# A change to a kernel

A Trainium2 kernel in raw Bass. Each change is traced through the code before it is run; then its result is given, and at the end why.

## The inputs

From the reference program:

~~~python
kernel_name = 'mk_adj_ffn_d2_adj_r2_6a599c'
~~~

The reference program's inputs, by name, type and shape:

~~~text
x: float32 [128, 128, 128]
adj: int32 [128, 128, 128]
L0_gnn_W: float32 [128, 128]
L0_gnn_a_1: float32 [128, 1]
L0_gnn_a_2: float32 [128, 1]
L0_gnn_a_12: float32 [128, 128]
L0_gnn_W_1: float32 [128, 128]
L0_gnn_W_2: float32 [128, 128]
L0_ffn_gate_w: float32 [128, 8]
L0_ffn_gate_b: float32 [8]
L0_ffn_w1: float32 [8, 128, 512]
L0_ffn_b1: float32 [8, 512]
L0_ffn_w2: float32 [8, 512, 128]
L0_ffn_b2: float32 [8, 128]
L1_gnn_W: float32 [128, 128]
L1_gnn_a: float32 [2, 128]
L1_gnn_bias: float32 [128]
L1_ffn_W_gat: float32 [128, 16]
L1_ffn_att_src: float32 [4, 4]
L1_ffn_att_dst: float32 [4, 4]
L1_ffn_b_gat: float32 [16]
L1_ffn_ln_gamma: float32 [16]
L1_ffn_ln_beta: float32 [16]
L1_ffn_W1: float32 [4, 128, 256]
L1_ffn_b1: float32 [4, 256]
L1_ffn_W2: float32 [4, 256, 128]
L1_ffn_b2: float32 [4, 128]
L1_ffn_edge_index: int32 [2, 524288]
~~~

## The kernel

This version passes the check below. Parts that the changes do not touch are left out, as marked.

~~~python
import math
from contextlib import ExitStack
import concourse.bass as bass
from concourse import mybir
ALU = mybir.AluOpType
ACT = mybir.ActivationFunctionType
F32 = mybir.dt.float32
BF16 = mybir.dt.bfloat16
I32 = mybir.dt.int32
U32 = mybir.dt.uint32
AX_X = mybir.AxisListType.X
P = 128
GRAPHS = NODES = FEAT = 128
PER = 4
GROUPS = GRAPHS // PER
WIDE = PER * FEAT
EPS = 1e-5
SLOPE = 0.2
# ... lines 19 to 45 left out
UNIT = 4
# ... lines 47 to 60 left out
def ge(engine, semaphore, value):
    if isinstance(value, int) and value <= 0:
        return
    engine.wait_ge(semaphore, value)
def across(ap, n):
    return bass.AP(ap.tensor, 0, [[0, P], [1, n]])
def live(n, total=GROUPS):
    return not isinstance(n, int) or 0 <= n < total
# ... lines 69 to 80 left out
    def __init__(self, sem, tag, stats, scratch, rstd, shift, before=None):
# ... lines 82 to 102 left out
        act.activation(self.scratch[:, 1, :], self.scratch[:, 2, :], ACT.Sqrt).then_inc(self.rooted, 1)
    def dve_behind_root(self, dve):
        s, t = self.scratch, self.stats
        dve.wait_ge(self.rooted, self.turn + 1)
        dve.reciprocal(self.rstd[:, :], s[:, 1, :]).then_inc(self.made, 1)
        dve.tensor_tensor(s[:, 0, :], t[:, :, 1], t[:, :, 4], ALU.add).then_inc(self.made, 1)
        dve.wait_ge(self.made, self.steps + 7)
        dve.scalar_tensor_tensor(self.shift[:, :], s[:, 0, :], -0.5, self.rstd[:, :], ALU.mult, ALU.mult).then_inc(self.done, 1)
class SumNorm:
    def __init__(self, sem, stats, mean, scratch, rstd, shift, squares, before=None):
        if before is None:
            self.made, self.rooted, self.done = (sem(f"norm_{n}_x0") for n in ("step", "root", "done"))
        else:
            self.made, self.rooted, self.done = before.made, before.rooted, before.done
        self.turn = 0 if before is None else before.turn + 1
        self.steps = 6 * self.turn
        self.stats, self.mean, self.scratch, self.rstd, self.shift, self.squares = stats, mean, scratch, rstd, shift, squares
    def dve_before_root(self, dve):
        s, t = self.scratch, self.stats
        last = t[:, -PER:, :]
        spread, sq = s[:, 0, 0:PER], s[:, 0, PER:2 * PER]
        dve.tensor_tensor(spread, last[:, :, 1], last[:, :, 4], ALU.subtract).then_inc(self.made, 1)
        dve.wait_ge(self.made, self.steps + 1)
        dve.scalar_tensor_tensor(sq, spread, 0.25 * FEAT, spread, ALU.mult, ALU.mult).then_inc(self.made, 1)
        dve.wait_ge(self.made, self.steps + 2)
        dve.tensor_tensor(sq, sq, last[:, :, 2], ALU.add).then_inc(self.made, 1)
        dve.wait_ge(self.made, self.steps + 3)
        dve.tensor_tensor(last[:, :, 0], sq, last[:, :, 5], ALU.add).then_inc(self.made, 1)
        dve.wait_ge(self.made, self.steps + 4)
        dve.wait_ge(self.squares, (self.turn + 1) * (t.shape[1] // PER - 1))
        dve.tensor_scalar(s[:, 2, :], t[:, :, 0], 1.0 / FEAT, EPS, ALU.mult, ALU.add).then_inc(self.made, 1)
    def act_root(self, act):
        act.wait_ge(self.made, self.steps + 5)
        act.activation(self.scratch[:, 1, :], self.scratch[:, 2, :], ACT.Sqrt).then_inc(self.rooted, 1)
    def dve_behind_root(self, dve):
        dve.wait_ge(self.rooted, self.turn + 1)
        dve.reciprocal(self.rstd[:, :], self.scratch[:, 1, :]).then_inc(self.made, 1)
        dve.wait_ge(self.made, self.steps + 6)
        dve.tensor_tensor(self.shift[:, :], self.mean, self.rstd[:, :], ALU.mult).then_inc(self.done, 1)
class Attention:
    def __init__(self, sem, layer, x, masked, stats, rstd, shift, ident, w, view, small, banks, masked_s, key_made):
        def s(name):
            return sem(f"g{layer}_{name}")
        self.first = layer == 0
        self.x, self.masked, self.stats, self.rstd, self.shift, self.ident, self.w = x, masked, stats, rstd, shift, ident, w
        self.sides = 2 if self.first else 1
        self.feat, self.featT = view(0, 2, PER, FEAT), view(1024, 2, PER, NODES)
        self.deep = 3 if self.first else 4
        self.columns = self.sides * FEAT + 1
        self.right = view(2048, self.deep, PER, self.columns)
        self.near = slice((self.sides - 1) * FEAT, self.columns)
        self.queries = view(5136, 2, PER, NODES)
        self.low, self.score = view(6160, PER, NODES), view(6672, 2, PER, NODES)
# ... lines 156 to 161 stand in the diff
        self.b_right = banks[:, 2:2 + self.sides, :].rearrange("p b i -> p (b i)").rearrange("p (v s i) -> p v s i", v=PER, s=self.sides)
        self.normed, self.turned, self.featT_s, self.asked, self.queries_s, self.righted, self.right_s = map(
            s, ("normed", "turned", "featT", "asked", "queries", "righted", "right"))
        self.scored, self.low_s, self.score_s, self.below_s, self.exped, self.probs_turned, self.probsT_s, self.out_s = map(
            s, ("scored", "low", "score", "below", "exped", "probs_turned", "probsT", "out"))
# ... lines 167 to 172 stand in the diff
                act.wait_ge(self.probs_turned, n + 1)
                ge(act, self.out_s, n)
                act.activation(self.probsT[:, :, :], self.b_probsT[:, :, :], ACT.Copy).then_inc(self.probsT_s, 1)
            if live(b):
                act.wait_ge(self.scored, b + 1)
                ge(act, self.score_s, b)
                act.activation(self.low[:, :, :], self.b_score[:, :, :], ACT.Copy, scale=SLOPE).then_inc(self.low_s, 1)
            if live(a):
                act.wait_ge(self.turned, a + 1)
                ge(act, self.scored, a - 1)
                act.activation(self.featT[:, (u + 3) % 2, :, :], self.b_featT[:, :, :], ACT.Copy).then_inc(self.featT_s, 1)
            if live(f):
                ge(act, self.turned, f - 1)
                normalise(act, self.feat[:, (u + 4) % 2, :, :], self.x, self.rstd, self.shift, f).then_inc(self.normed, 1)
            if live(b):
                act.wait_ge(self.below_s, b + 1)
                ge(act, self.probs_turned, b - 1)
                for v in range(PER):
                    last = act.activation(self.probs[:, (u + 2) % 2, v, :], self.score[:, (u + 2) % 2, v, :], ACT.Exp,
                                          bias=self.below[:, (u + 2) % 2, v:v + 1])
                last.then_inc(self.exped, 1)
    def pe_step(self, pe, n, u):
            w = self.w
            b, a = n + 2, n + 3
            if live(n):
                pe.wait_ge(self.exped, n + 1)
                ge(pe, self.probsT_s, n)
                for v in range(PER):
                    last = pe.transpose(self.b_probsT[:, v, :], self.probs[:, u % 2, v, :], self.ident)
                last.then_inc(self.probs_turned, 1)
            if live(b):
                f = self.featT[:, (u + 2) % 2, :, :]
                ge(pe, self.score_s, b)
                pe.matmul(self.b_score[:, :, :], w["fill"], self.masked[:, bass.ds(b * PER, PER), :], start=True, stop=False)
                pe.wait_ge(self.featT_s, b + 1)
                pe.matmul(self.b_score[:, :, :], w["key_side"], f, start=False, stop=False)
                for v in range(PER):
                    last = pe.matmul(self.b_score[:, v, :], f[:, v, :], w["query_side"], start=False, stop=(v == PER - 1))
                last.then_inc(self.scored, 1)
            if live(a):
                pe.wait_ge(self.normed, a + 1)
                ge(pe, self.featT_s, a)
                for v in range(PER):
                    last = pe.transpose(self.b_featT[:, v, :], self.feat[:, (u + 3) % 2, v, :], self.ident)
                last.then_inc(self.turned, 1)
            if live(n):
                pe.wait_ge(self.probsT_s, n + 1)
                pe.wait_ge(self.right_s, n + 1)
                ge(pe, self.updated, n)
                for v in range(PER):
                    last = pe.matmul(self.b_near[:, v, 0:FEAT + 1], self.probsT[:, v, :], self.right[:, n % self.deep, v, self.near], start=True, stop=True)
                last.then_inc(self.out_s, 1)
            if live(a):
                f = self.featT[:, (u + 3) % 2, :, :]
                pe.wait_ge(self.featT_s, a + 1)
                ge(pe, self.right_s, a)
                for v in range(PER):
                    last = pe.matmul(self.b_right[:, v, :, :], f[:, v, :], w["other"], start=True, stop=True)
                last.then_inc(self.righted, 1)
# ... lines 232 to 238 stand in the diff
                act.wait_ge(self.turned, a + 1)
                ge(act, self.scored, a - 1)
                act.activation(self.featT[:, (u + 3) % 2, :, :], self.b_featT[:, :, :], ACT.Copy).then_inc(self.featT_s, 1)
            if live(n):
                act.wait_ge(self.probs_turned, n + 1)
                ge(act, self.out_s, n)
                act.activation(self.probsT[:, :, :], self.b_probsT[:, :, :], ACT.Copy).then_inc(self.probsT_s, 1)
            if live(m):
                act.wait_ge(self.held, m + 1)
                act.activation(self.under[:, :, :], self.out[:, :, :], ACT.Relu, scale=-1.0).then_inc(self.under_s, 1)
            if live(b):
                act.wait_ge(self.righted, b + 1)
                ge(act, self.held, b - 2)
                act.activation(self.right[:, b % self.deep, :, 0:2 * FEAT], self.b_right.rearrange("p v s i -> p v (s i)"), ACT.Copy).then_inc(self.right_s, 1)
            if live(m):
                act.wait_ge(self.under_s, m + 1)
                ge(act, self.updated, m)
                act.activation(self.grown[:, :, :], self.under[:, :, :], ACT.Exp, scale=-1.0).then_inc(self.grown_s, 1)
            if live(a):
                act.wait_ge(self.asked, a + 1)
                ge(act, self.scored, a - 1)
                act.activation(self.queries[:, (u + 3) % 2, :, :], self.b_queries[:, :, :], ACT.Identity, bias=self.w["key_side"]).then_inc(self.queries_s, 1)
            if live(f):
                ge(act, self.turned, f - 1)
# ... lines 263 to 268 stand in the diff
                                          bias=self.below[:, (u + 2) % 2, v:v + 1])
                last.then_inc(self.exped, 1)
    def pe_step_first(self, pe, n, u, first, middle):
            w = self.w
            b, a = n + 2, n + 3
            if live(b):
                f = self.featT[:, (u + 2) % 2, :, :]
                ge(pe, self.score_s, b)
                pe.wait_ge(self.masked_s, b + 1)
                pe.matmul(self.b_score[:, :, :], w["fill"], self.masked[:, bass.ds(b * PER, PER), :], start=True, stop=False)
                pe.wait_ge(self.queries_s, b + 1)
                for v in range(PER):
                    pe.matmul(self.b_score[:, v, :], self.queries[:, (u + 2) % 2, v, :], f[:, v, :], start=False, stop=False)
                    last = pe.matmul(self.b_score[:, v, :], f[:, v, :], w["query_side"], start=False, stop=(v == PER - 1))
                last.then_inc(self.scored, 1)
            if live(a):
                pe.wait_ge(self.normed, a + 1)
                ge(pe, self.featT_s, a)
                ge(pe, self.queries_s, a)
                for v in range(PER):
                    last = pe.transpose(self.b_featT[:, v, :], self.feat[:, (u + 3) % 2, v, :], self.ident)
                last.then_inc(self.turned, 1)
            if live(n):
                first()
                pe.wait_ge(self.exped, n + 1)
                ge(pe, self.probsT_s, n)
                for v in range(PER):
                    last = pe.transpose(self.b_probsT[:, v, :], self.probs[:, u % 2, v, :], self.ident)
                last.then_inc(self.probs_turned, 1)
            if live(a):
                f = self.featT[:, (u + 3) % 2, :, :]
                pe.wait_ge(self.featT_s, a + 1)
                ge(pe, self.queries_s, a)
                pe.matmul(self.b_queries[:, :, :], w["bilinear"], f, start=True, stop=True).then_inc(self.asked, 1)
                ge(pe, self.right_s, a)
                for v in range(PER):
                    last = pe.matmul(self.b_right[:, v, :, :], f[:, v, :], w["other"], start=True, stop=True)
                last.then_inc(self.righted, 1)
            if live(n):
                pe.wait_ge(self.probsT_s, n + 1)
                pe.wait_ge(self.right_s, n + 1)
                ge(pe, self.held, n)
                for v in range(PER):
                    last = pe.matmul(self.b_near[:, v, 0:FEAT + 1], self.probsT[:, v, :], self.right[:, n % self.deep, v, self.near], start=True, stop=True)
                last.then_inc(self.out_s, 1)
            middle()
    def dve_held(self, dve, m):
        if not live(m):
            return
        dve.wait_ge(self.out_s, m + 1)
        dve.reciprocal(self.share[:, :].unsqueeze(2), self.b_near[:, :, FEAT:FEAT + 1]).then_inc(self.shared, 1)
        dve.wait_ge(self.shared, m + 1)
        for v in range(PER):
            if self.first:
                last = dve.scalar_tensor_tensor(self.out[:, v, :], self.b_near[:, v, 0:FEAT], self.share[:, v:v + 1], self.right[:, m % self.deep, v, 0:FEAT],
                                                ALU.mult, ALU.add)
            else:
# ... lines 326 to 337 stand in the diff
        if not live(a):
            return
        dve.wait_ge(self.righted, a + 1)
        ge(dve, self.out_s, a - 3)
        dve.tensor_tensor(self.right[:, a % 4, :, 0:FEAT], self.b_right[:, :, 0, :],
                          self.w["bias"].unsqueeze(1).to_broadcast([P, PER, FEAT]), ALU.add).then_inc(self.right_s, 1)
    def dve_updated(self, dve, m):
        if not live(m):
            return
        mine = self.x[:, m * PER:(m + 1) * PER, :]
        if self.first:
            dve.wait_ge(self.grown_s, m + 1)
            dve.scalar_tensor_tensor(self.out[:, :, :], self.grown[:, :, :], -1.0, self.out[:, :, :], ALU.add, ALU.max).then_inc(self.elu, 1)
            dve.wait_ge(self.elu, m + 1)
            dve.tensor_tensor(mine, mine, self.out[:, :, :], ALU.add).then_inc(self.updated, 1)
        if self.first and m % 8 != 7:
            return
        dve.wait_ge(self.updated, m + 1)
        bn(dve, self.stats, self.x, m).then_inc(self.stats_s, 1)
class Gate:
    def __init__(self, sem, x, updated, chunk, ident, weight, featT, b_featT, b_out, into, stats, squared):
        self.stats, self.squared, self.squares = stats, squared, sem("gate_squares")
        self.turned, self.featT_s, self.projected, self.kept = (sem(f"gate_{n}") for n in ("turned", "featT", "projected", "kept"))
        self.x, self.updated, self.chunk, self.ident, self.weight, self.into = x, updated, chunk, ident, weight, into
        self.featT, self.b_featT, self.b_out = featT, b_featT, b_out
    def pe_turn(self, pe, g):
        pe.wait_ge(self.updated, g + 1)
        ge(pe, self.featT_s, g)
        for v in range(PER):
            last = pe.transpose(self.b_featT[:, v, :], self.x[:, g * PER + v, :], self.ident)
        last.then_inc(self.turned, 1)
    def act_copy(self, act, g):
        act.wait_ge(self.turned, g + 1)
        ge(act, self.projected, g)
        act.activation(self.featT[:, :, :], self.b_featT[:, :, :], ACT.Copy).then_inc(self.featT_s, 1)
    def pe_project(self, pe, g):
        pe.wait_ge(self.featT_s, g + 1)
        ge(pe, self.kept, g)
        for v in range(PER):
            last = pe.matmul(self.b_out[:, v, :], self.featT[:, v, :], self.weight, start=True, stop=True)
        last.then_inc(self.projected, 1)
    def dve_keep(self, dve, g):
        dve.wait_ge(self.projected, g + 1)
        at = g % self.chunk * PER
        dve.tensor_scalar(self.into[:, at:at + PER, :], self.b_out[:, :, :], 1.0, None, ALU.mult).then_inc(self.kept, 1)
    def act_square(self, act, g):
        act.wait_ge(self.kept, g + 1)
        ge(act, self.squares, g - g // self.chunk)
        for v in range(PER):
            q = g * PER + v
            last = act.activation(self.squared[:, v, :], self.x[:, q, :], ACT.Square, bias=self.into[:, g % self.chunk * PER + v, EXPERTS:EXPERTS + 1],
                                  accum_out=self.stats[:, q, 0:1])
        last.then_inc(self.squares, 1)
class Projection:
    def __init__(self, sem, tag, x, rstd, shift, ident, weight, cols, into, view, banks, lo=0, turned_in=(0, 1), put_in=(2, 3)):
# ... lines 393 to 398 left out
    def act_step(self, act, n, u):
            a, f = n + 1, n + 2
            if live(a):
# ... lines 402 to 404 left out
            if live(f):
                ge(act, self.turned, f - 1)
                normalise(act, self.feat[:, u % 2, :, :], self.x, self.rstd, self.shift, f).then_inc(self.normed, 1)
    def pe_step(self, pe, n, u):
            a = n + 1
            if live(a):
# ... lines 411 to 415 left out
            if live(n):
# ... lines 417 to 424 left out
def front(nc, sem, a, x, x_in, stats, scratch, rstd, shift, masked, tab, W, fills, ident, ones, upto, row_id, wanted, counted, found,
          keys_dram, slots_dram, rows_dram, edges_dram, ids_dram, table_dram, block, ping, ids, ids_in, known, free_semaphores):
    with ExitStack() as ctx:
# ... lines 428 to 442 left out
        banks = ctx.enter_context(nc.psum_tensor("banks", [P, 8, 512], F32))
# ... lines 444 to 455 left out
        att0 = Attention(sem, 0, x, masked, stats, rstd, shift, ident,
# ... lines 457 to 482 left out
        gate = Gate(sem, x, att0.updated, GATED, ident, gate_w[:, :], of(spare, 1024, PER, NODES),
# ... lines 484 to 486 left out
        for c in range(CHUNKS):
            cols = slice(c * ROWS, (c + 1) * ROWS)
            x0_norms.append(SumNorm(sem, stats[:, cols, :], logits[:, :, EXPERTS], scratch[:, :, cols], rstd[:, cols], shift[:, cols], gate.squares,
                                    x0_norms[-1] if c else None))
        route, less, exped, chosen_s, ranked, placed, ordered, routed = (sem(f"route_{n}") for n in (
            "step", "less", "exp", "chosen", "ranked", "placed", "order", "done"))
        LAG, CHUNK = 12, GROUPS // 4
        gat = Projection(sem, "gat", x, rstd, shift, ident, gat_w[:, :], TAB, tab, view, banks, 4112, (1, 1), (3, 3))
        gat_norms = []
        for c in range(GROUPS // CHUNK):
            cols = slice(c * CHUNK * PER, (c + 1) * CHUNK * PER)
            gat_norms.append(Norm(sem, "gat", stats[:, cols, :], scratch[:, :, cols], rstd[:, cols], shift[:, cols], gat_norms[-1] if c else None))
        gnn1_norms = []
        for c in range(GROUPS // CHUNK):
            cols = slice(c * CHUNK * PER, (c + 1) * CHUNK * PER)
            gnn1_norms.append(Norm(sem, "gnn1", stats[:, cols, :], scratch[:, :, cols], rstd[:, cols], shift[:, cols], gnn1_norms[-1] if c else None))
        ROOTED_AT, BEHIND_AT = {1: 1, 9: 2, 17: 3}, {1: 1, 9: 2, 17: 3}
        tabled = sem("tabled")
        sent_normed, sent = sem("sent_normed"), (sem("sent_even"), sem("sent_odd"))
        STEPS = EXPERTS * SLOT_GROUPS
        w1, w2 = view(0, 2, HIDDEN), view(1024, 2, HC, FEAT)
        RING = 5
        rows = [view(7168 + k * PER * SLOT, PER, SLOT) for k in range(RING)]
        rowsT, hid, res = view(9768, 2, WIDE), view(2048, 2, HC, WIDE), view(6144, 2, PER, FEAT)
        b_rowsT = banks[:, 0, :].rearrange("p (r i) -> p r i", r=PER)
        b_hid, b_res = banks[:, 1:4, :], banks[:, 4:6, :].rearrange("p u (r i) -> p u r i", r=PER)
        w_in, res_out = ((sem(f"x0_{n}_even"), sem(f"x0_{n}_odd")) for n in ("w", "out"))
        rows_in = [sem(f"x0_rows{k}") for k in range(RING)]
        rows_turned, rowsT_s, hid_mm, hid_s, res_mm, res_s = (sem(f"x0_{n}") for n in ("turned", "rowsT", "hid_mm", "hid", "res_mm", "res"))
        slots_v = slots_dram.rearrange("(k p r) d -> k p r d", p=P, r=PER)
        tokens_v = rows_dram.rearrange("(b i) d -> i b d", i=NODES)
        token_s, marked, unwritten = sem("x0_token"), sem("marked"), sem("unwritten")
        got = view(9232, 2, PER, FEAT)
        came, added, got_stats = (sem("got_even"), sem("got_odd")), sem("got_added"), sem("got_stats")
        BATCH, SEARCH, FETCHED = 8, 8, 7
        def rank_views():
            free = from_to["sorted"][1]
            def part_of(lo, *shape):
                names = "abcd"[:len(shape)]
                return free[:, lo:lo + math.prod(shape)].rearrange(f"p ({' '.join(names)}) -> p {' '.join(names)}", **dict(zip(names, shape)))
            hot_node = free[:, 0:BATCH * P].bitcast(BF16).rearrange("p (u c j) -> p u c j", u=2, c=BATCH)
            hot_graph = free[:, BATCH * P:3 * BATCH * P].bitcast(BF16).rearrange("p (u c j) -> p u c j", u=2, c=BATCH)
            lo = 3 * BATCH * P
            return (hot_node, hot_graph, part_of(lo, 3 * P), part_of(lo + 3 * P, 3 * P).bitcast(I32), part_of(lo + 6 * P, 2, FAN),
                    part_of(lo + 7 * P, 2, FAN).bitcast(I32))
        held, whole, below = (adjacent[:, c, 0:2 * P].bitcast(F32) for c in range(3))
        held_v = held.rearrange("p (q m) -> p q m", m=MATES)
        b_held, b_upto, b_whole = banks[:, 0, 0:2 * P], banks[:, 1, 0:P], banks[:, 2, 0:P]
        span_s, rank, hot, counted_s, summed, ranked_s = (sem(f"rank_{n}") for n in ("span", "step", "hot", "counted", "summed", "done"))
        flat_adj = adjacent[:, :, :].rearrange("p c f -> p (c f)").bitcast(F32)
        in_arena = view(10256, 4, SEARCH, FAN)
        in_masks = flat_adj[:, SEARCH * FAN:4 * SEARCH * FAN].rearrange("p (u c f) -> p u c f", u=3, c=SEARCH)
        fetched = [in_arena[:, u, :, :] for u in range(4)] + [in_masks[:, u, :, :] for u in range(3)]
# ... lines 540 to 546 stand in the diff
        HALVED = 4
        TURNS_AFTER = {0: (0, 1, 2, 3), 9: (4,), 10: (5, 6, 7), 19: (8,), 20: (9, 10, 11), 29: (12,), 30: (13,), 31: (14,), 32: (15,), 41: (16,),
                       42: (17,), 43: (18,), 44: (19,), 53: (20,), 54: (21,), 56: (22,), 57: (23,), 66: (24,), 67: (25,), 69: (26,), 71: (27,)}
        from_to = {}
        REPEAT = 16
        key, spread_a, spread_b = (view(k * COLS, COLS).bitcast(I32) for k in range(3))
        KEY_PARTS = ((spread_a, 2 * MATES * NODES * (UNITS - 1) << LOG_NODES), (spread_b, 2 * NODES << 6),
                     (spread_a, NODE_BIT << 16), (spread_b, 3 * NODE_BIT << LOG_NODES))
        def clears(table):
            return -(-(math.prod(table.shape) // P) // (CLEAR * REPEAT))
        def clear(sp, table, done):
            flat = table.rearrange("(p r) d -> p (r d)", p=P)
            width = math.gcd(flat.shape[1], CLEAR)
            for c in range(clears(table)):
                part = flat[:, c * CLEAR * REPEAT:min((c + 1) * CLEAR * REPEAT, flat.shape[1])].rearrange("p (r w) -> p r w", w=width)
                sp.dma_start(part, zeros[:, 0:width].unsqueeze(1).to_broadcast(list(part.shape))).then_inc(done, 16)
        @block.vector
        def _(dve):
            steps = [0]
            def step(ins):
                ins.then_inc(made, 1)
                steps[0] += 1
            def join():
                dve.wait_ge(made, steps[0])
            def link(ins):
                step(ins)
                join()
            def mirrored(a, b, c):
                va = a[:, :].rearrange("p (m t c) -> p m t c", t=2, c=c)
                vb = b[:, :].rearrange("p (m t c) -> p m t c", t=2, c=c)
                for t, op in ((0, ALU.min), (1, ALU.max)):
                    step(dve.tensor_tensor(vb[:, :, t, :], va[:, :, 0, :], va[:, :, 1, ::-1], op))
                join()
            def upwards(a, b, c):
                va = a.rearrange("p (m t c) -> p m t c", t=2, c=c)
                vb = b.rearrange("p (m t c) -> p m t c", t=2, c=c)
                for t, op in ((0, ALU.min), (1, ALU.max)):
                    step(dve.tensor_tensor(vb[:, :, t, :], va[:, :, 0, :], va[:, :, 1, :], op))
                join()
            def across_halves(a, b, q):
                cols = slice(q * HALF // 2, (q + 1) * HALF // 2)
                va, vb = a[:, :].rearrange("p (t c) -> p t c", t=2), b[:, :].rearrange("p (t c) -> p t c", t=2)
                for t, op in ((0, ALU.min), (1, ALU.max)):
                    step(dve.tensor_tensor(vb[:, t, cols], va[:, 0, cols], va[:, 1, cols], op))
            def sort():
                a, b = ping, pong
                link(dve.tensor_scalar(b[:, :], a[:, :], sense[:, 0:1], None, ALU.mult))
                a, b = b, a
                for k in range(1, LOG_COLS):
                    mirrored(a, b, 1 << (k - 1))
                    a, b = b, a
                    yield "row"
                    for j in range(k - 2, -1, -1):
# ... lines 600 to 670 left out
            link(dve.memset(att0.right[:, :, :, 2 * FEAT:2 * FEAT + 1], 1.0))
# ... lines 672 to 674 left out
            dve.tensor_reduce(gat_w[:, GAT:TAB], att_part[:, :, :].rearrange("p a (h e) -> p (a h) e", h=HEADS), AX_X, ALU.add).then_inc(gat_made, 1)
            advance(4)
            asked = [0]
            def link2(ins):
                ins.then_inc(route, 1)
                asked[0] += 1
                dve.wait_ge(route, asked[0])
            def wide(ap):
                return ap.unsqueeze(2).to_broadcast([P, ROWS, EXPERTS])
            def choose(c):
                L = logits[:, :, 0:EXPERTS]
                dve.wait_ge(x0_norms[c].done, c + 1)
                link2(dve.tensor_tensor(L, L, wide(x0_norms[c].rstd), ALU.mult))
                link2(dve.tensor_tensor(L, L, gate_b[:, :].unsqueeze(1).to_broadcast([P, ROWS, EXPERTS]), ALU.add))
                link2(dve.tensor_reduce(best[:, :], L, AX_X, ALU.max))
                dve.tensor_tensor(work[:, :, :], L, wide(best[:, :]), ALU.subtract).then_inc(less, 1)
                dve.wait_ge(less, c + 1)
                link2(dve.scalar_tensor_tensor(L, work[:, :, :], 0.0, order[:, :].unsqueeze(1).to_broadcast([P, ROWS, EXPERTS]), ALU.is_equal, ALU.mult))
                link2(dve.tensor_reduce(first_of[:, :], L, AX_X, ALU.max))
                if c:
                    link2(dve.tensor_copy(taken[:, :, 0:1], ahead[:, :, ROWS:ROWS + 1]))
                link2(dve.tensor_tensor(taken[:, :, 1:ROWS + 1].rearrange("p e n -> p n e"), L, wide(first_of[:, :]), ALU.is_equal))
                flat = "p e n -> p (e n)"
                dve.tensor_tensor_scan(ahead[:, :, :].rearrange(flat), resets[:, :, :].rearrange(flat), taken[:, :, :].rearrange(flat), 0.0,
                                       ALU.mult, ALU.add).then_inc(chosen_s, 1)
            def place(c):
                cols = slice(c * ROWS, (c + 1) * ROWS)
                dve.wait_ge(exped, c + 1)
                link2(dve.tensor_reduce(prob[:, :], grown[:, :, :], AX_X, ALU.add))
                link2(dve.reciprocal(prob[:, :], prob[:, :]))
                dve.wait_ge(ranked, c + 1)
                dve.tensor_tensor(work[:, :, :], b_place[:, :, :].rearrange("p e n -> p n e"), taken[:, :, 1:ROWS + 1].rearrange("p e n -> p n e"),
                                  ALU.mult).then_inc(placed, 1)
                dve.wait_ge(placed, c + 1)
                link2(dve.tensor_reduce(best[:, :], work[:, :, :], AX_X, ALU.add))
                link2(dve.tensor_scalar(base[:, :], first_of[:, :], -float(CAPACITY), float(EXPERTS * CAPACITY - 1), ALU.mult, ALU.add))
                link2(dve.tensor_scalar(kept[:, :], best[:, :], float(CAPACITY), None, ALU.is_le))
                link2(dve.scalar_tensor_tensor(base[:, :], best[:, :], float(CAPACITY), base[:, :], ALU.min, ALU.add))
                link2(dve.tensor_tensor(mark[:, cols, 1], prob[:, :], kept[:, :], ALU.mult))
                link2(dve.tensor_scalar(kept[:, :], kept[:, :], -float(1 << 20), float(1 << 20), ALU.mult, ALU.add))
                link2(dve.tensor_tensor(base[:, :], base[:, :], kept[:, :], ALU.add))
                link2(dve.tensor_copy(send[:, cols], base[:, :]))
                dve.sem_inc(routed, 1)
            dve.wait_ge(gate_in, 32)
            dve.wait_ge(gate_summed, 1)
            dve.scalar_tensor_tensor(gate_w[:, 0:EXPERTS], b_centre_gate, -1.0 / FEAT, gate_w[:, 0:EXPERTS], ALU.mult, ALU.add).then_inc(gate_centred, 1)
            dve.memset(gate_w[:, EXPERTS:EXPERTS + 1], -1.0 / FEAT).then_inc(gate_centred, 1)
            for n in range(-2, LAST_OF[-1] + 3):
                if n - 1 in PROJECTED:
                    g = PROJECTED[n - 1]
                    if g == 0:
                        dve.wait_ge(ordered, 6)
                        link2(dve.tensor_copy(order[:, :], order_i[:, :]))
# ... lines 728 to 733 stand in the diff
                    x0_norms[LAST_OF.index(n - 1)].dve_behind_root(dve)
                    choose(LAST_OF.index(n - 1))
                if n - 2 in LAST_OF:
                    place(LAST_OF.index(n - 2))
                advance(2 if n > GATED and n % 2 == 0 and n <= GROUPS else 1)
                att0.dve_updated(dve, n - 1)
                if n in LAST_OF:
                    dve.wait_ge(att0.stats_s, LAST_OF.index(n) + 1)
                    x0_norms[LAST_OF.index(n)].dve_before_root(dve)
            def combine(n):
                dve.wait_ge(came[n % 2], 16 * (n // 2 + 1))
                mine = x[:, n * PER:(n + 1) * PER, :]
                dve.tensor_tensor(mine, mine, got[:, n % 2, :, :], ALU.add).then_inc(added, 1)
                dve.wait_ge(added, n + 1)
                bn(dve, stats, x, n).then_inc(got_stats, 1)
            for level in range(LEVELS):
                step(dve.tensor_scalar(signs[:, level, :], ident, sense[:, 7 + level:8 + level], None, ALU.mult))
            join()
            for _ in sorter:
                pass
            joined = 0
            dve.sem_inc(sorted_s, 1)
            table, tiles = from_to["sorted"]
            hot_node, hot_graph, span, span_i, part, part_i = rank_views()
            tiles_u = tiles[:, :].bitcast(U32)
            link(dve.tensor_copy(coarse[:, :], table[:, 0:COLS:FAN]))
            step(dve.tensor_scalar(part_i[:, 0, :], coarse[:, :].bitcast(I32), LOG_NODES, MATES - 1, ALU.logical_shift_right, ALU.bitwise_and))
            step(dve.tensor_scalar(part_i[:, 1, :], coarse[:, :].bitcast(I32), LOG_NODES + 7, 8 * NODES - MATES, ALU.logical_shift_right, ALU.bitwise_and))
            join()
            link(dve.tensor_tensor(part_i[:, 1, :], part_i[:, 1, :], part_i[:, 0, :], ALU.bitwise_or))
            link(dve.tensor_scalar(part_i[:, 0, :], coarse[:, :].bitcast(I32), LOG_NODES + 1, NODES - 1, ALU.logical_shift_right, ALU.bitwise_and))
            link(dve.tensor_copy(part[:, :, :], part_i[:, :, :]))
            dve.wait_ge(span_s, 1)
            link(dve.tensor_copy(span[:, :], span_i[:, :]))
            for c in range(FAN // BATCH):
                ge(dve, counted_s, c - 1)
                cols = slice(c * BATCH, (c + 1) * BATCH)
                dve.tensor_tensor(hot_node[:, c % 2, :, :], span[:, 0:P].unsqueeze(1).to_broadcast([P, BATCH, P]),
                                  part[:, 0, cols].unsqueeze(2).to_broadcast([P, BATCH, P]), ALU.is_equal).then_inc(hot, 1)
                dve.tensor_tensor(hot_graph[:, c % 2, :, :], span[:, P:3 * P].unsqueeze(1).to_broadcast([P, BATCH, 2 * P]),
                                  part[:, 1, cols].unsqueeze(2).to_broadcast([P, BATCH, 2 * P]), ALU.is_equal).then_inc(hot, 1)
            link(dve.memset(att1.right[:, :, :, FEAT:FEAT + 1], 1.0))
            dve.wait_ge(counted_s, FAN // BATCH)
            dve.tensor_copy(held[:, :], b_held).then_inc(rank, 1)
            dve.wait_ge(summed, 2)
            rows_f = found[:, 1, :]
            below_0, below_1 = below[:, 0:P], below[:, P:2 * P]
            link(dve.tensor_copy(whole[:, 0:P], b_whole))
            link(dve.tensor_tensor_scan(below_0, ones[:, 0:1].to_broadcast([P, P]), whole[:, 0:P], 0.0, ALU.mult, ALU.add))
            link(dve.tensor_tensor(below_0, below_0, whole[:, 0:P], ALU.subtract))
            link(dve.tensor_tensor(below_0, below_0, held_v[:, :, 1], ALU.subtract))
            link(dve.tensor_tensor(below_1, below_0, b_upto, ALU.add))
            link(dve.tensor_tensor(below_0, below_1, held_v[:, :, 0], ALU.subtract))
            link(dve.tensor_scalar(rows_f, below[:, :], -1.0, 0.0, ALU.add, ALU.max))
# ... lines 788 to 796 left out
            def search():
# ... lines 798 to 804 left out
                dve.tensor_reduce(counts[:, cols], before[:, :, :], AX_X, ALU.add).then_inc(looked, 1)
                dve.wait_ge(looked, n + 1)
            for n in range(-3, GROUPS + 1):
# ... lines 808 to 830 left out
                if n == CHUNK + 6:
# ... lines 832 to 834 left out
                    link(dve.tensor_reduce(counted, tiles[:, :], AX_X, ALU.add))
# ... lines 836 to 891 left out
        def _(pe):
# ... lines 893 to 909 left out
            for n in range(-3, LAST_OF[-1] + 2):
                turned_now, projected_now = PROJECTED.get(n + 1), PROJECTED.get(n)
                def first():
# ... lines 913 to 918 left out
                att0.pe_step_first(pe, n, n % 4, first, middle)
# ... lines 920 to 986 left out
        def _(act):
# ... lines 988 to 1011 left out
            for n in range(-4, LAST_OF[-1] + 3):
# ... lines 1013 to 1016 left out
                att0.act_step_first(act, n, n % 4)
# ... lines 1018 to 1021 left out
                for c in range(CHUNKS):
                    if n == LAST_OF[c] + 1:
                        act.wait_ge(less, c + 1)
                        act.activation(grown[:, :, :], work[:, :, :], ACT.Exp).then_inc(exped, 1)
# ... lines 1026 to 1076 left out
        def _(pool):
# ... lines 1078 to 1095 left out
            for n in range(GROUPS):
                if n == GROUPS - GATED:
                    pool.wait_ge(att0.out_s, GROUPS)
# ... lines 1099 to 1126 left out
def edges_and_experts1(nc, sem, a, x, rstd, shift, node, found, counted, source_ids, row_id, table_dram, edges_dram, out, ident, ones, block, ping, ids, rows, ids_in, rows_in, known, tabled, tables):
# ... lines 1128 to 1130 left out
    with ExitStack() as ctx:
# ... lines 1132 to 1140 left out
        reached, through, plan_f = sb("reached", [P, UNITS]), sb("through", [P, 4]), sb("plan_f", [P, 4])
# ... lines 1142 to 1154 left out
        mean, var, root, half, first = (sb(f"gat_{n}", [P, UNIT]) for n in ("mean", "var", "root", "half", "first"))
        s4, one, rank, w_taken = (sb(n, [P, UNIT, E]) for n in ("s4", "gates", "rank", "w_taken"))
        equals, ahead, earlier = sb("equals", [P, UNIT, E, E]), sb("ahead", [P, UNIT, E, E]), sb("earlier", [P, E, E])
# ... lines 1158 to 1170 left out
        step_s, scored, exped, gap_s, gap_exped = (sem(f"w_{n}") for n in ("step", "scored", "exped", "gap", "gap_exped"))
# ... lines 1172 to 1189 left out
        def _(dve):
# ... lines 1191 to 1205 left out
            link(dve.tensor_reduce(most[:, :], pair_degree[:, :], AX_X, ALU.max), "most")
# ... lines 1207 to 1227 left out
            link(dve.tensor_reduce(flag[:, 0:1], b_most, AX_X, ALU.max))
# ... lines 1229 to 1231 left out
            link(dve.tensor_reduce(flag[0:1, 2:3], reached[0:1, 0:UNITS - 1], AX_X, ALU.add))
# ... lines 1233 to 1235 left out
            for k in range(4):
                link(dve.tensor_scalar(reached[:, :], b_due, turn_f[:, k:k + 1], None, ALU.is_le))
                link(dve.tensor_reduce(through[:, k:k + 1], reached[:, :], AX_X, ALU.add))
# ... lines 1239 to 1261 left out
            link(dve.scalar_tensor_tensor(S, S, SLOPE, S, ALU.mult, ALU.max))
            dve.wait_ge(consts_in, 64)
            link(dve.tensor_tensor(C, to, last_node[:, GAT:ROW].unsqueeze(1).to_broadcast([P, GRAPHS, HEADS]), ALU.add))
            link(dve.scalar_tensor_tensor(C, C, SLOPE, C, ALU.mult, ALU.max))
# ... lines 1266 to 1298 left out
            def turn(came, unit, theirs, after):
# ... lines 1300 to 1319 left out
                step(dve.scalar_tensor_tensor(flat, flat, SLOPE, flat, ALU.mult, ALU.max))
# ... lines 1321 to 1326 left out
                step(dve.tensor_reduce(newtop[:, :, :], by_head, AX_X, ALU.max))
# ... lines 1328 to 1335 left out
                dve.tensor_scalar(top[:, mine, :], newtop[:, :, :], 1.0, None, ALU.mult).then_inc(scored, 1)
                take(dve, exped, 2)
# ... lines 1338 to 1343 left out
                step(dve.tensor_reduce(sums[:, :, :], by_head, AX_X, ALU.add))
# ... lines 1345 to 1348 left out
                step(dve.tensor_reduce(got[:, :, :], msg[:, :, :, :].rearrange("p t k c -> p t c k"), AX_X, ALU.add))
# ... lines 1350 to 1358 left out
                then(dve.tensor_reduce(mean[:, :], A, AX_X, ALU.add))
                then(dve.scalar_tensor_tensor(A, per16(mean[:, :]), 1.0 / GAT, A, ALU.mult, ALU.subtract))
                then(dve.tensor_tensor(B, A, A, ALU.mult))
                then(dve.tensor_reduce(var[:, :], B, AX_X, ALU.add))
# ... lines 1363 to 1372 left out
                then(dve.tensor_reduce(s4[:, :, :], A.rearrange("p n (h e) -> p n e h", h=HEADS), AX_X, ALU.add))
# ... lines 1374 to 1377 left out
                step(dve.tensor_reduce(first[:, :], s4[:, :, :], AX_X, ALU.max))
                settle()
                dve.tensor_tensor(w_taken[:, :, :], s4[:, :, :], per4(first[:, :]), ALU.subtract).then_inc(gap_s, 1)
                then(dve.tensor_tensor(equals[:, :, :, :], equals[:, :, :, :], earlier[:, :, :].unsqueeze(1).to_broadcast(FACES), ALU.mult))
                then(dve.tensor_tensor(ahead[:, :, :, :], ahead[:, :, :, :], equals[:, :, :, :], ALU.add))
                then(dve.tensor_reduce(rank[:, :, :], ahead[:, :, :, :], AX_X, ALU.add))
                take(dve, gap_exped, 1)
                then(dve.scalar_tensor_tensor(one[:, :, :], rank[:, :, :], 1.5, w_taken[:, :, :], ALU.is_lt, ALU.mult))
                then(dve.tensor_reduce(first[:, :], one[:, :, :], AX_X, ALU.add))
                then(dve.reciprocal(first[:, :], first[:, :]))
                step(dve.tensor_tensor(one[:, :, :], one[:, :, :], per4(first[:, :]), ALU.mult))
# ... lines 1389 to 1484 left out
        def _(act):
# ... lines 1486 to 1497 left out
            def turn(mine, before):
# ... lines 1499 to 1511 left out
                take(act, scored, 1)
                act.activation(sc[:, :, :, :], sc[:, :, :, :], ACT.Exp).then_inc(exped, 1)
                act.activation(fade[:, :, :], fade[:, :, :], ACT.Exp).then_inc(exped, 1)
# ... lines 1515 to 1567 left out
def build(nc, a, out):
# ... lines 1569 to 1574 left out
    with ExitStack() as top:
# ... lines 1576 to 1594 left out
        with ExitStack() as ctx:
# ... lines 1596 to 1635 left out
            def _(dve):
# ... lines 1637 to 1650 left out
                for layer, fill in enumerate((-9e15, -1e12)):
                    dve.tensor_scalar(fills[:, layer, :], ident[:, :], fill / SLOPE, None, ALU.mult)
# ... lines 1653 to 1715 left out
~~~

## The check

Each version is built for the chip and then run in the instruction-level simulator with its race detector on. The run must end, and the outputs must be finite and agree with the reference within bounds. A version can fail by a data race, a semaphore race, a deadlock, NaN or inf, wrong values, a read of memory that it has not written, or a refusal by the build. The simulator fills memory that was never written with NaN and refuses most reads of bytes that still belong to an earlier tile. The race detector takes semaphore waits and drains, with what follows from them, as order. Queue order serves between TensorE's matmuls and transposes, except in the row-tile case below; on another engine it does not order a compute instruction's write after an earlier compute instruction's read, whatever the distance. It also counts as data races, when nothing orders them, two engines on one PSUM bank and 32-partition quadrant, reads included; two matmuls from different row tiles of one tiling mode into one bank and quadrant; and two Pool instructions in which different Q7 cores both read or both write the same 16 partitions, the cores being counted from each operand's start partition. A wait on an engine's compute instruction covers its earlier compute instructions. Most reads of SBUF or PSUM bytes last written under another tensor's name are refused, padding included.

## Change 1, to the kernel above

~~~diff
--- before.py
+++ after.py
@@ -156,6 +156,7 @@
         self.probs, self.probsT = view(7696, 2, PER, NODES), view(8720, PER, NODES)
         self.out, self.under, self.grown = view(9232, PER, FEAT), view(9744, PER, FEAT), view(10256, PER, FEAT)
         self.below, self.share = small[:, 0:2 * PER].rearrange("p (u v) -> p u v", u=2), small[:, 2 * PER:3 * PER]
+        self.raw = small[:, 3 * PER:4 * PER]
         self.b_featT, self.b_queries, self.b_probsT, self.b_score = (
             banks[:, k, :].rearrange("p (v i) -> p v i", v=PER) for k in (0, 0, 4, 5))
         self.b_near = banks[:, 6:8, :].rearrange("p b (w i) -> p (b w) i", w=2)
@@ -167,6 +168,8 @@
         self.shared, self.held, self.under_s, self.grown_s, self.elu, self.updated, self.stats_s = map(
             s, ("shared", "held", "under", "grown", "elu", "updated", "stats"))
         self.masked_s = masked_s
+        if self.first:
+            self.highest = s("highest")
     def act_step(self, act, n, u):
             b, a, f = n + 2, n + 3, n + 4
             if live(n):
@@ -232,7 +235,7 @@
     def act_step_first(self, act, n, u):
             m, b, a, f = n - 1, n + 2, n + 3, n + 4
             if live(b):
-                act.wait_ge(self.scored, b + 1)
+                act.wait_ge(self.highest, b + 1)
                 ge(act, self.score_s, b)
                 act.activation(self.low[:, :, :], self.b_score[:, :, :], ACT.Copy, scale=SLOPE).then_inc(self.low_s, 1)
             if live(a):
@@ -263,6 +266,7 @@
                 normalise(act, self.feat[:, (u + 4) % 2, :, :], self.x, self.rstd, self.shift, f).then_inc(self.normed, 1)
             if live(b):
                 act.wait_ge(self.below_s, b + 1)
+                act.wait_ge(self.score_s, b + 1)
                 ge(act, self.probs_turned, b - 1)
                 for v in range(PER):
                     last = act.activation(self.probs[:, (u + 2) % 2, v, :], self.score[:, (u + 2) % 2, v, :], ACT.Exp,
@@ -326,12 +330,22 @@
                 q = self.x[:, m * PER + v, :]
                 last = dve.scalar_tensor_tensor(q, self.b_near[:, v, 0:FEAT], self.share[:, v:v + 1], q, ALU.mult, ALU.add)
         last.then_inc(self.held if self.first else self.updated, 1)
+    def dve_highest(self, dve, b):
+        if not live(b):
+            return
+        dve.wait_ge(self.scored, b + 1)
+        dve.tensor_reduce(self.raw[:, :], self.b_score[:, :, :], AX_X, ALU.max, negate=True).then_inc(self.highest, 1)
+        dve.wait_ge(self.highest, b + 1)
+        ge(dve, self.exped, b - 1)
+        dve.scalar_tensor_tensor(self.below[:, b % 2, :], self.raw[:, :], SLOPE, self.raw[:, :], ALU.mult, ALU.min).then_inc(self.below_s, 1)
     def dve_scores(self, dve, b):
         if not live(b):
             return
         dve.wait_ge(self.low_s, b + 1)
         ge(dve, self.exped, b - 1)
         dve.tensor_tensor(self.score[:, b % 2, :, :], self.b_score[:, :, :], self.low[:, :, :], ALU.max).then_inc(self.score_s, 1)
+        if self.first:
+            return
         dve.wait_ge(self.score_s, b + 1)
         dve.tensor_reduce(self.below[:, b % 2, :], self.score[:, b % 2, :, :], AX_X, ALU.max, negate=True).then_inc(self.below_s, 1)
     def dve_biased(self, dve, a):
@@ -540,7 +554,7 @@
         before = flat_adj[:, 0:SEARCH * FAN].rearrange("p (c f) -> p c f", c=SEARCH)
         fetched_s, compared, looked = [sem(f"fetched{u}") for u in range(FETCHED)], sem("compared"), sem("looked")
         early = [att0.normed, att0.turned, att0.featT_s, att0.asked, att0.queries_s, att0.righted, att0.right_s, att0.scored, att0.low_s, att0.score_s,
-                 att0.below_s, att0.exped, att0.probs_turned, att0.probsT_s, att0.out_s, att0.shared, att0.held, att0.under_s, att0.grown_s, att0.elu,
+                 att0.below_s, att0.highest, att0.exped, att0.probs_turned, att0.probsT_s, att0.out_s, att0.shared, att0.held, att0.under_s, att0.grown_s, att0.elu,
                  att0.updated, att0.stats_s, gate.turned, gate.featT_s, gate.projected, gate.kept, gate.squares, route, less, exped, chosen_s, ranked, placed, ordered, routed,
                  half_ready, turned, copied, rows_turned, rowsT_s, hid_mm, hid_s, res_mm, *rows_in, *w_in, sent_normed, *sent]
         HALF, BLOCKS = COLS // 2, COLS // P
@@ -728,6 +742,7 @@
                         dve.tensor_copy(mark[:, :, 0], mark_i[:, :]).then_inc(marked, 1)
                     gate.dve_keep(dve, g)
                     dve.wait_ge(gate.kept, g + 1)
+                att0.dve_highest(dve, n + 2)
                 att0.dve_held(dve, n - 1)
                 att0.dve_scores(dve, n + 2)
                 if n - 1 in LAST_OF:
~~~

### Trace

1. The hunks, in order.
- Adds `self.raw = small[:, 3 * PER:4 * PER]`: columns 12 to 15 of `small` (SBUF), shape [128, 4], for both layers.
- Adds the semaphore `highest`, layer 0 only.
- `act_step_first`: the `low` copy out of `b_score` (PSUM bank 5) waits on `highest >= b + 1` in place of `scored >= b + 1`.
- `act_step_first`: the Exp block gains `act.wait_ge(self.score_s, b + 1)`.
- New `dve_highest`: reads bank 5, writes `raw`, reads `raw`, writes `below[:, b % 2, :]`; touches `scored`, `highest`, `exped`, `below_s`. `dve_scores` returns early for layer 0, dropping the wait on `score_s` and the old reduce into `below`.
- `early` gains `att0.highest`.
- The DVE loop calls `att0.dve_highest(dve, n + 2)` before `dve_held(n - 1)`.

2. Does `raw` lie inside `small`? `below` takes columns 0 to 7 and `share` 8 to 11; 12 columns were in use. The allocation of `small` is in the lines left out, and the diff does not touch it, so its width cannot be formed. Within the printed lines, `raw` overlaps neither `below` nor `share`, and its first access is the write by `tensor_reduce` at b = 0, under the same tensor.

3. Bank 5, the readers. The Trainium skill, PSUM — Partial Sum Buffer, states that two engines on one bank and quadrant collide, reads against reads included. For group b there are four parties: PE writes, the DVE reduce, the ACT `low` copy, the DVE `tensor_tensor` max.
- Reduce after PE: `dve.wait_ge(self.scored, b + 1)`; `scored` rides on the last matmul.
- ACT copy after the reduce: `act.wait_ge(self.highest, b + 1)`. The dropped `scored` wait follows from it, since the reduce itself waited on `scored`.
- DVE max after the ACT copy: `dve.wait_ge(self.low_s, b + 1)`.
- PE rewrite for b + 1: `ge(pe, self.score_s, b)` with the next index gives `score_s >= b + 1`. That max is the later DVE instruction, so it covers the reduce, and through `low_s` the ACT copy.
Numbers: b = 0 runs scored 1, highest 1, low_s 1, score_s 1; b = 15 runs each to 16; b = 31 to 32. The chain is serial, and bank 5 has one engine at a time.

4. `raw`, read after write. `dve.wait_ge(self.highest, b + 1)` stands between the reduce and the `scalar_tensor_tensor`; `highest` has one incrementer, once per group. Closed by that line.

5. `raw`, write after read. `raw` has one slot. The `scalar_tensor_tensor` of group b reads it and increments `below_s`; the reduce of group b + 1 overwrites it. Does anything but queue order separate them? DVE never waits on `below_s`. The reduce of b + 1 waits on `scored >= b + 2`. That matmul group was issued behind `ge(pe, self.score_s, b + 1)`, the DVE max of group b. In the DVE program of trip n = b − 2 the order is `dve_highest(b)`, `dve_held`, `dve_scores(b)`, so the max comes after the read of `raw`, and a wait on it covers the earlier instruction. For b = 0: read of `raw`, max (score_s 1), PE (scored 2), reduce of group 1. For b = 30: score_s 31, scored 32, reduce of group 31. Ordered through PE on every trip.

6. `below[:, b % 2, :]`. Write after read: the slot was last read by the Exp of b − 2, which brings `exped` to b − 1; `ge(dve, self.exped, b - 1)` precedes the write. For b = 0 and 1 the wait is skipped and the slots are fresh; b = 2 waits for 1; b = 31 for 30. Read after write: `act.wait_ge(self.below_s, b + 1)`. The ACT slot is `(u + 2) % 2` with u = n % 4, which has the parity of b: n = −2 gives u = 2, slot 0, b = 0.

7. The removed block. `below_s` used to imply `score_s`; now `below_s` comes earlier than the max, and the new `act.wait_ge(self.score_s, b + 1)` orders the Exp after the write of `score`. The removed `dve.wait_ge(self.score_s, b + 1)` guarded only the reduce's read of `score`. The rewrite of a `score` slot by group b + 2 waits on `exped >= b + 1`, which follows the Exp, which follows score_s. `low` is rewritten behind `ge(act, self.score_s, b)`. Layer 1 has `first` false, keeps the old tail, and `act_step` never names `highest`.

8. Deadlock? DVE trip n now blocks first on `scored >= n + 3`. PE issues that in the first block of its trip n, needing `score_s >= n + 2` (DVE trip n − 1), `masked_s`, and `queries_s >= n + 3` (ACT trip n − 1, a = n + 2). The new point is that `dve_held(n - 1)` now sits behind this wait. Does PE need `held(n − 1)` before scoring? `ge(pe, self.held, n)` is in the last block of PE trip n, after the scoring; PE trip n − 1 needs `held >= n − 1`, from DVE trip n − 1. ACT trip n − 1 needs `held >= n − 1` and, at its end, `below_s` and `score_s >= n + 2`, all DVE trip n − 1. `act_step_first` of trip n opens on `highest >= n + 3`, which DVE gives before `dve_held`. `exped >= n + 1` comes from ACT trip n − 2. `gate.dve_keep` is ahead of the new call and waits on `projected`; `first`, `middle`, `PROJECTED` and the producer of `masked_s` are left out. `masked_s >= b + 1` waiting on `held` of b − 3 is not shown by any printed line. With n = −2: PE scores group 0, DVE reduces, ACT copies, DVE maxes. With n = 29 (b = 31) the last call is live; from n = 30 `live(32)` returns. No cycle among the printed waits.

9. Values. `raw` = −M, with M the row maximum of the raw scores. The old bias was −max(M, 0.2M), leaky ReLU being monotone. The new one is min(0.2·raw, raw). M = 5: min(−1, −5) = −5. M = −5: raw = 5, min(1, 5) = 1, and −leaky(−5) = 1. A fully masked row has M near −4.5e16: the bias is 0.2·|M| and `score` is `low` = 0.2·s. Is a rounding mismatch possible? `view` offsets (6160 to 6672 for 512 elements) do not show the dtype; `view(k * COLS, COLS).bitcast(I32)` keeps an element count suited to four bytes, which points to fp32. Then ACT's scale and DVE's multiply each round the same fp32 product once, and the exponent of the maximum is 0. Were the two to differ at magnitude 9e15, Exp could overflow; that needs a fully masked row and a narrower `score` than `below`.

10. Legality. The reduce has one PSUM input, [128, 4, 128] to [128, 4], with `negate=True` on VectorE, which may read PSUM. The `scalar_tensor_tensor` has two SBUF inputs, both `raw`, starting at partition 0, and an immediate scalar.

11. `early`. `highest` ends at 32; its last wait is ACT's `highest >= 32`, followed by `low_s`, and DVE's own. The clearing code is left out; `highest` is waited on earlier than `low_s`, `exped` and `out_s` of the same group, so any order that covers those covers it. One more semaphore is small growth; the total cannot be formed.

12. Weighing. No printed line gives a fault. The riskiest new access is the overwrite of `raw`, closed by `ge(pe, self.score_s, b)` followed by `dve.wait_ge(self.scored, b + 1)`; next is the bank 5 reduce, closed by `act.wait_ge(self.highest, b + 1)`. The open items are the unseen width of `small`, which would be met at build, the semaphore count, and masked-row rounding. The forecast is a pass.

Verdict before the run: it passes the check (chance of passing: 66 in 100).

### Result

The version passed the check.

## Why change 1 passed

A near version failed with a data race:

~~~text
PsumBankConflict: PSUM bank conflict (core 0): DVE READ(banks) and the earlier Activation READ(banks) both use PSUM bank 5, partitions 0-31, and nothing orders them: the earlier instruction is Activation instruction #16 and engine DVE is only synchronized with Activation instructions through #11.
Prior Instruction I-8995 : ACT Activation wait:S[g0_scored]>=1 out=[dt.float32@arena_set+6160:[[12416, 128], [1, 512]]] in=[dt.float32@banks_set+2560:[[4096, 128], [1, 512]], 0, 0.2, 0] func=ActivationFunctionType.Copy  update:S[g0_low]++1
[cut]
~~~

From that version to this one (the hunks that bear on the fault; 3 others are left out):

~~~diff
--- before.py
+++ after.py
@@ -169,4 +169,6 @@
             s, ("shared", "held", "under", "grown", "elu", "updated", "stats"))
         self.masked_s = masked_s
+        if self.first:
+            self.highest = s("highest")
     def act_step(self, act, n, u):
             b, a, f = n + 2, n + 3, n + 4
@@ -235,5 +236,5 @@
             m, b, a, f = n - 1, n + 2, n + 3, n + 4
             if live(b):
-                act.wait_ge(self.scored, b + 1)
+                act.wait_ge(self.highest, b + 1)
                 ge(act, self.score_s, b)
                 act.activation(self.low[:, :, :], self.b_score[:, :, :], ACT.Copy, scale=SLOPE).then_inc(self.low_s, 1)
@@ -330,15 +331,22 @@
                 last = dve.scalar_tensor_tensor(q, self.b_near[:, v, 0:FEAT], self.share[:, v:v + 1], q, ALU.mult, ALU.add)
         last.then_inc(self.held if self.first else self.updated, 1)
+    def dve_highest(self, dve, b):
+        if not live(b):
+            return
+        dve.wait_ge(self.scored, b + 1)
+        dve.tensor_reduce(self.raw[:, :], self.b_score[:, :, :], AX_X, ALU.max, negate=True).then_inc(self.highest, 1)
+        dve.wait_ge(self.highest, b + 1)
+        ge(dve, self.exped, b - 1)
+        dve.scalar_tensor_tensor(self.below[:, b % 2, :], self.raw[:, :], SLOPE, self.raw[:, :], ALU.mult, ALU.min).then_inc(self.below_s, 1)
     def dve_scores(self, dve, b):
         if not live(b):
             return
-        dve.wait_ge(self.scored, b + 1)
-        dve.tensor_reduce(self.raw[:, :], self.b_score[:, :, :], AX_X, ALU.max, negate=True).then_inc(self.below_s, 1)
-        dve.wait_ge(self.below_s, 2 * b + 1)
+        dve.wait_ge(self.low_s, b + 1)
         ge(dve, self.exped, b - 1)
-        dve.scalar_tensor_tensor(self.below[:, b % 2, :], self.raw[:, :], SLOPE, self.raw[:, :], ALU.mult, ALU.min).then_inc(self.below_s, 1)
-        dve.wait_ge(self.low_s, b + 1)
         dve.tensor_tensor(self.score[:, b % 2, :, :], self.b_score[:, :, :], self.low[:, :, :], ALU.max).then_inc(self.score_s, 1)
-        dve.wait_ge(self.below_s, 2 * b + 2)
+        if self.first:
+            return
+        dve.wait_ge(self.score_s, b + 1)
+        dve.tensor_reduce(self.below[:, b % 2, :], self.score[:, b % 2, :, :], AX_X, ALU.max, negate=True).then_inc(self.below_s, 1)
     def dve_biased(self, dve, a):
         if not live(a):
@@ -735,4 +743,5 @@
                     gate.dve_keep(dve, g)
                     dve.wait_ge(gate.kept, g + 1)
+                att0.dve_highest(dve, n + 2)
                 att0.dve_held(dve, n - 1)
                 att0.dve_scores(dve, n + 2)
~~~

The risky new access is the VectorE `tensor_reduce` of `b_score`, PSUM bank 5, which ScalarE also reads for the `low` copy. The Trainium skill, PSUM — Partial Sum Buffer, states the deciding rule: two engines on one bank and quadrant collide even when both only read, and colliding readers mostly get wrong data. The message applies the same rule.

In the near version both readers of group 0 waited only on `scored`, since `ge(act, self.score_s, b)` is skipped at b = 0: `act.wait_ge(self.scored, b + 1)` before the copy, and `dve.wait_ge(self.scored, b + 1)` before the reduce. The message names I-8995, the copy with `wait:S[g0_scored]>=1`, scale 0.2, reading `banks_set+2560`, which is 5 × 512 elements, bank 5, for group 0. The DVE half is cut. It is likely the reduce into `raw`, because the `tensor_tensor` max stood behind `dve.wait_ge(self.low_s, b + 1)`.

The passing version has the same reduce behind the same `scored` wait. It is protected by `.then_inc(self.highest, 1)` on the reduce and `act.wait_ge(self.highest, b + 1)` before the copy. The bank then goes matmuls, reduce, copy, max, and `ge(pe, self.score_s, b)` holds back the next group's matmuls.

The single slot `raw` is rewritten only after `scored >= b + 2`, which follows the max of group b, issued after the read of `raw`. A run on the chip: not run.

The trace in hindsight. Step 3 decided it, naming `act.wait_ge(self.highest, b + 1)` as the line that separates the two readers of bank 5. Step 5 closed the overwrite of `raw`.

Step 11 holds on the printed lines. ScalarE waits on `highest` before the copy that increments `low_s`, and DVE waits on `highest` in `dve_highest`, before its own `dve.wait_ge(self.low_s, b + 1)` in `dve_scores`, so an order behind that wait covers both.

Steps 2, 8 and 11 rested on left-out lines. The pass settles, for the check, the width of `small`, the extra semaphore and the absence of deadlock. Step 9 inferred fp32; the message confirms `dt.float32` for `low` at 6160.

To carry over. When a change adds a VectorE read of a PSUM bank and quadrant that ScalarE also reads, a wait by both on the matmul's semaphore does not order them; check that one reader is ordered after the other, as here by a wait on a semaphore incremented by the other reader's instruction.
